# A change to a kernel

A Trainium2 kernel in Tile for eight cores. Each change is traced through the code before it is run; then its result is given, and at the end why.

## The inputs

From the reference program:

~~~python
kernel_name = 'mk_vit_tower_d1_tok_img1024_r4_7b8331'
~~~

The reference program's inputs, by name, type and shape, before any split over the cores:

~~~text
x: bfloat16 [8, 512, 256, 4]
L0_tok_weight: bfloat16 [256, 4]
L0_tok_weighted_sum: bfloat16 [256, 256]
L0_attn_qkv_w: bfloat16 [768, 256]
L0_attn_qkv_b: bfloat16 [768]
L0_attn_out_w: bfloat16 [256, 256]
L0_attn_out_b: bfloat16 [256]
L0_ffn_Wg: bfloat16 [256, 8]
L0_ffn_bg: bfloat16 [8]
L0_ffn_W1: bfloat16 [8, 256, 1024]
L0_ffn_b1: bfloat16 [8, 1024]
L0_ffn_W2: bfloat16 [8, 1024, 256]
L0_ffn_b2: bfloat16 [8, 256]
~~~

## The kernel

This version passes the check below.

~~~python
import re as re_
import numpy as np
from contextlib import ExitStack
from concourse import mybir, bass
from concourse.masks import make_identity
FP = mybir.dt.float32
FR = mybir.dt.float32r
BF = mybir.dt.bfloat16
I32 = mybir.dt.int32
AF = mybir.ActivationFunctionType
OP = mybir.AluOpType
AX = mybir.AxisListType
ET = mybir.EngineType
P = 128
S, D, H, HD, E, HID = 512, 256, 16, 16, 8, 1024
NT = S // P
SHUF = [HD] * 32
def input_shard_spec():
    return {"x": (("core_a", "core_b", "hbm"), None, None, None)}
def rope_tables():
    pos = np.arange(S, dtype=np.float32)
    freqs = np.arange(HD // 2, dtype=np.float32)
    inv = (1.0 / np.power(np.float32(2500.0), freqs / np.float32(HD // 2))).astype(np.float32)
    th = pos[:, None] * inv[None, :]
    c, s = np.cos(th), np.sin(th)
    tab = np.stack([np.concatenate([c, c], axis=1), np.concatenate([-s, s], axis=1)], axis=1).astype(np.float32)
    return np.ascontiguousarray(tab.reshape(NT, P, 2 * HD).transpose(1, 0, 2))
LOG = []
NID = None
class Buf:
    def __init__(self, key, make, allowed=None):
        self.key, self.make, self.allowed, self.users, self.slot, self.t = key, make, allowed, 0, None, None
        self.lock, self.owner = 0.0, None
class Op:
    def __init__(self, eng, fn, deps, use, cls):
        self.eng = eng
        self.fn, self.deps, self.use, self.cls = fn, deps, use, cls
        self.succ, self.nd, self.ready, self.path = [], 0, 0.0, 0.0
class Graph:
    LAT = 110.0
    gap, fill, start, ahead = 20, 270, 0.0, False
    hold, step = 0.0, 1.0
    def __init__(self, slots, filler=None, filler_cls=0, fast=False):
        self.ops, self.slots, self.filler, self.filler_cls, self.fast = [], slots, filler, filler_cls, fast
    def op(self, eng, fn, deps=(), use=(), cls=0):
        o = Op(eng, fn, [d for d in deps if d is not None], list(use), cls)
        for b in o.use:
            b.users += 1
        self.ops.append(o)
        return o
    def at(self, ns):
        o = Op({}, None, [], [], 0)
        o.ready = ns
        self.ops.append(o)
        return o
    def wanted(self, o, e, now, running, avail):
        for q in avail if self.ahead else ():
            if now < q.ready < now + self.hold * o.eng[e] and q.cls >= o.cls + self.step:
                if min(q.eng, key=lambda k: q.eng[k]) == e:
                    return True
        for t, r in running:
            w = t + self.LAT - now
            if w < self.hold * o.eng[e]:
                for q in r.succ:
                    if q.cls >= o.cls + self.step and q.nd == 1 and min(q.eng, key=lambda k: q.eng[k]) == e:
                        return True
        return False
    def emit(self):
        for o in self.ops:
            o.nd = len(o.deps)
            for d in o.deps:
                d.succ.append(o)
        for o in reversed(self.ops):
            tail = max((s.path for s in o.succ), default=0.0)
            o.path = tail + (min(o.eng.values()) if o.eng else 0.0) + self.LAT
        free = {k: list(range(n)) for k, n in self.slots.items()}
        busy = {}
        events = []
        avail = []
        def done(o, t):
            for s in o.succ:
                s.nd -= 1
                s.ready = max(s.ready, t + self.LAT)
                if s.nd == 0:
                    avail.append(s)
        for o in self.ops:
            if not o.eng:
                done(o, o.ready)
            elif o.nd == 0 and not o.deps:
                avail.append(o)
        now, left = 0.0, sum(1 for o in self.ops if o.eng)
        tick, ns, fast = [0, 0.0], 0.0, self.fast
        def pe_time(ns):
            nonlocal fast
            w = int(now // 3410)
            if w != tick[0]:
                fast = tick[1] >= 1610 and w == tick[0] + 1
                tick[0], tick[1] = w, 0.0
            tick[1] += ns
            return ns if fast else ns * 1.6
        busy["PE"] = self.start
        running, locks = [], []
        nfill = sum(1 for o in self.ops if o.eng and o.cls >= self.filler_cls)
        while left:
            progress = True
            while progress:
                progress = False
                cand = [o for o in avail if o.ready <= now]
                cand.sort(key=lambda o: (-o.cls, -o.path))
                for o in cand:
                    engs = [e for e in o.eng if busy.get(e, 0.0) <= now]
                    engs = [e for e in engs if all(b.lock <= now or b.owner == e for b in o.use if b.key == "b")]
                    if not engs:
                        continue
                    new = [b for b in o.use if b.slot is None]
                    took = []
                    for b in new:
                        f = free[b.key]
                        g = next((g for g in (b.allowed or [(i,) for i in f]) if all(i in f for i in g)), None)
                        if g is None:
                            break
                        for i in g:
                            f.remove(i)
                        took.append((b, g))
                    if len(took) < len(new):
                        for b, g in took:
                            free[b.key].extend(g)
                        continue
                    e = min(engs, key=lambda q: o.eng[q])
                    if self.hold and e != "PE" and self.wanted(o, e, now, running, avail):
                        for b, g in took:
                            free[b.key].extend(g)
                        continue
                    for b, g in took:
                        b.slot = g
                        b.t = b.make(g[0])
                    n0 = NID()
                    o.fn(e)
                    LOG.append((now, e, o.eng[e], n0, NID(), o.cls))
                    busy[e] = now + (pe_time(o.eng[e]) if e == "PE" else o.eng[e])
                    running.append((busy[e], o))
                    locks.append(busy[e] + self.LAT)
                    for b in o.use:
                        b.lock, b.owner = busy[e] + self.LAT, e
                    avail.remove(o)
                    left -= 1
                    nfill -= o.cls >= self.filler_cls
                    progress = True
            locks = [t for t in locks if t > now]
            nxt = [t for t, _ in running] + [o.ready for o in avail if o.ready > now] + locks
            nxt += [b for b in busy.values() if b > now]
            assert nxt, "no operation can start"
            if self.filler and nfill and busy.get("PE", 0.0) <= now and min(nxt) - now > self.gap:
                if free["b"]:
                    self.filler(free["b"][-1])
                    busy["PE"] = now + pe_time(self.fill)
            now = min(nxt + [b for b in busy.values() if b > now])
            for r in [r for r in running if r[0] <= now]:
                running.remove(r)
                o = r[1]
                for b in o.use:
                    b.users -= 1
                    if b.users == 0:
                        free[b.key].extend(b.slot)
                done(o, r[0])
        return now
def kernel(tc, ins, outs):
    nc = tc.nc
    global NID
    def NID():
        return int(re_.findall(r'\d+', nc.get_next_instruction_name())[0])
    x = ins["x"]
    out = outs[0]
    pe, dve, act, pool_e, sp = nc.tensor, nc.vector, nc.scalar, nc.gpsimd, nc.sync
    with ExitStack() as ctx:
        const = ctx.enter_context(tc.sbuf_pool(name="const", bufs=1))
        big = ctx.enter_context(tc.sbuf_pool(name="big", bufs=1))
        stx = ExitStack()
        ps = ctx.enter_context(tc.psum_pool(name="ps", bufs=1))
        PS = ps.tile([P, 8, 512], FP, name="PS")
        stp = stx.enter_context(tc.sbuf_pool(name="stp", bufs=1))
        ctx.enter_context(tc.manual_schedule(engines={ET.PE, ET.Activation, ET.DVE, ET.Pool}))
        def pview(i, shape, dt):
            if len(shape) == 3 and shape[1:] == [2, 512]:
                return PS[:, i:i + 2, :]
            v = PS[:, i, :]
            v = v if dt == FP else v.bitcast(dt)
            n = int(np.prod(shape[1:]))
            return v[:, 0:n] if len(shape) == 2 else v[:, 0:n].rearrange("p (a b) -> p a b", b=shape[2])
        def bank(slots, shape, dt):
            return Buf("b", lambda i: pview(i, shape, dt), slots)
        ONE = {k: [(i,) for i in v] for k, v in {"p": (7, 6, 5, 4, 3, 2, 1, 0), "f": (4, 5, 6, 7), "f2": (4, 5, 6, 7, 0, 1, 2, 3)}.items()}
        ONE["s"] = [(0, 1), (2, 3)]
        def sbuf(pool, key, shape, dt):
            return Buf(key, lambda s: pool.tile(shape, dt, tag=f"{key}_{s}", name=f"{key}_{s}", bufs=1))
        def cp(e, o, i):
            if e == "ACT":
                act.copy(out=o, in_=i)
            elif e == "DVE":
                dve.tensor_copy(o, i)
            else:
                pool_e.tensor_copy(o, i)
        warm_in = const.tile([P, 512], BF, name="warm_in")
        dve.memset(warm_in[:], 0.0)
        eps = const.tile([P, 1], FP, name="eps")
        dve.memset(eps[:], 1e-5)
        ident = const.tile([P, P], BF, name="ident")
        make_identity(nc, ident[:])
        act.preload_act_table_set("natural_log_exp_and_others")
        ws_nat = stp.tile([P, 2, D], BF, name="ws_nat")
        wbc = stp.tile([P, D, 4], BF, name="wbc")
        xs = [stp.tile([P, 1024], BF, name=f"x{t}") for t in range(NT)]
        qkvw_nat = stp.tile([P, 6, D], BF, name="qkvw_nat")
        tabs = stp.tile([P, NT, 2 * HD], FP, name="tabs")
        tabb = stp.tile([P, NT, 2 * HD], BF, name="tabb")
        qkvb = stp.tile([P, 768], BF, name="qkvb")
        qkvbp = stp.tile([P, 512], BF, name="qkvbp")
        ones = stp.tile([P, P], BF, name="ones")
        dve.memset(qkvb[:], 0.0)
        dve.memset(qkvbp[:], 0.0)
        dve.memset(ones[:], 1.0)
        def load_x(t):
            sp.dma_start(out=xs[t][:], in_=x[0, t * P:(t + 1) * P, :, :].rearrange("p i d -> p (i d)"))
        sp.dma_start(out=ws_nat[:], in_=ins["L0_tok_weighted_sum"][:].rearrange("(h p) i -> p h i", p=P))
        act.dma_start(out=wbc[:].rearrange("p o d -> p (o d)"),
                      in_=ins["L0_tok_weight"][:].rearrange("o d -> (o d)").unsqueeze(0).to_broadcast([P, 4 * D]))
        load_x(0)
        act.dma_start(out=qkvb[0:1, :], in_=ins["L0_attn_qkv_b"][:].unsqueeze(0))
        act.dma_start(out=tabs[:], in_=nc.inline_tensor(rope_tables(), name="rope_tab")[:, :, :])
        act.dma_start(out=qkvw_nat[:], in_=ins["L0_attn_qkv_w"][:].rearrange("(c p) d -> p c d", p=P))
        load_x(1)
        load_x(2)
        load_x(3)
        w1s, w2s = [], []
        for e in range(E):
            w1 = big.tile([P, 2, HID], BF, name=f"w1_{e}")
            sp.dma_start(out=w1[:], in_=ins["L0_ffn_W1"][e].rearrange("(k p) h -> p k h", p=P))
            w2 = big.tile([P, 8, D], BF, name=f"w2_{e}")
            sp.dma_start(out=w2[:], in_=ins["L0_ffn_W2"][e].rearrange("(k p) d -> p k d", p=P))
            w1s.append(w1)
            w2s.append(w2)
        qT = big.tile([P, 4, S], BF, name="qT")
        kT = big.tile([P, 4, S], BF, name="kT")
        vv = big.tile([P, NT, H, 32], BF, name="vv")
        h_sb = big.tile([P, NT, D], FR, name="h_sb")
        onT = big.tile([P, 4, S], FR, name="onT")
        x2T = big.tile([P, 2, S], BF, name="x2T")
        PT = big.tile([P, 4, NT, 4, P], BF, name="PT")
        wts = big.tile([P, NT, E], FP, name="wts")
        acc = big.tile([P, NT, D], FP, name="acc")
        rsc = stp.tile([P, 2 * H], FP, name="rsc")
        pool_e.memset(rsc[:, 0:H], 0.25 * 1024.0)
        pool_e.memset(rsc[:, H:2 * H], 1024.0)
        pads = [stp.tile([P, 2 * H, 32], BF, name=f"pad{i}") for i in range(NT)]
        chk = stp.tile([P, NT, 2 * H], FP, name="chk")
        wsT = stp.tile([P, 2, D], BF, name="wsT")
        weff = stp.tile([P, 4, 2, D], FR, name="weff")
        qkvT = stp.tile([P, 2, 768], BF, name="qkvT")
        outw_nat = const.tile([P, 2, D], BF, name="outw_nat")
        outb_nat = const.tile([P, 2], BF, name="outb_nat")
        wg = const.tile([P, 2, E], BF, name="wg")
        bgb = const.tile([P, E], BF, name="bgb")
        b1_nat = const.tile([64, P], BF, name="b1_nat")
        b2p = const.tile([P, D], BF, name="b2p")
        wpads = [const.tile([P, P], BF, name=f"wpad{t}") for t in range(NT)]
        ident_r = const.tile([P, P], FR, name="ident_r")
        outw_pad = const.tile([P, 2, H, 32], BF, name="outw_pad")
        outwT = const.tile([P, 4, D], FR, name="outwT")
        wgr = const.tile([P, 2, E], FR, name="wgr")
        b1T = const.tile([P, 64], FP, name="b1T")
        bad = const.tile([1, 1], I32, name="bad")
        G = Graph({"b": 8, "xT": 4, "xn": 2, "xnT": 2, "sq": 2, "qs": 2, "ra": 2, "rb": 2, "sm": 12}, lambda i: filler(i), -99)
        CK = 1.9
        G.gap, G.fill, G.hold, G.step, G.start = 60, 140, 0.5, 0.3, 700.0
        def filler(i):
            n = 512 if G.fill > 200 else 256
            pe.matmul(PS[:, i, 0:n], lhsT=warm_in[:, 0:P], rhs=warm_in[:, 0:n], start=True, stop=True)
        def pbank(shape, dt):
            return bank(ONE["p"], shape, dt)
        t_ws, t_w, t_qw, t_tab, t_qb = G.at(3650), G.at(4400), G.at(7050), G.at(5900), G.at(5100)
        t_x = [G.at(v) for v in (4850, 5850, 7850, 8650)]
        t_pool = G.at(11000)
        def pool_op(ns, f, deps=(), cls=0):
            return G.op({"POOL": ns}, lambda e: f(), deps, (), cls)
        def mk_pad(i):
            pool_e.memset(pads[i][:], 0.0)
            pool_e.memset(pads[i][:, 0:H, HD:HD + 1], -0.25)
            pool_e.memset(pads[i][:, H:2 * H, HD:HD + 2], 1.0)
        o_pads = [pool_op(1140, lambda i=i: mk_pad(i), cls=9 - i) for i in range(2)]
        o_pads += [pool_op(1140, lambda i=i: mk_pad(i), cls=6 - i) for i in range(2, 4)]
        o_vv = pool_op(1740, lambda: pool_e.memset(vv[:], 1.0), cls=5)
        def pool_dma(f):
            with nc.allow_non_contiguous_dma(reason="small constants"):
                f()
        def late_loads():
            pool_dma(lambda: (
                pool_e.dma_start(out=outw_nat[:], in_=ins["L0_attn_out_w"][:].rearrange("(c p) d -> p c d", p=P)),
                pool_e.dma_start(out=outb_nat[:], in_=ins["L0_attn_out_b"][:].rearrange("(c p) -> p c", p=P)),
                pool_e.dma_start(out=b1_nat[:], in_=ins["L0_ffn_b1"][:].rearrange("e (h p) -> (e h) p", p=P))))
        def late_loads2():
            pool_e.memset(b2p[:], 0.0)
            pool_e.dma_start(out=wg[:], in_=ins["L0_ffn_Wg"][:].rearrange("(k p) e -> p k e", p=P))
            pool_e.dma_start(out=bgb[:], in_=ins["L0_ffn_bg"][:].unsqueeze(0).to_broadcast([P, E]))
            pool_e.dma_start(out=b2p[0:E, :], in_=ins["L0_ffn_b2"][:])
        o_ll = pool_op(1800, late_loads, cls=3)
        o_ll2 = pool_op(1800, late_loads2, cls=2)
        def late_sets():
            pool_e.memset(outw_pad[:], 0.0)
            for t in range(NT):
                pool_e.memset(wpads[t][:], 0.0)
        o_ls = pool_op(1400, late_sets, cls=-1)
        t_ll = G.at(24000)
        def late_pool():
            pool_e.tensor_copy(outw_pad[:, :, :, 0:HD], outw_nat[:].rearrange("p c (h d) -> p c h d", d=HD))
            pool_e.tensor_copy(outw_pad[:, :, 0, HD], outb_nat[:])
        o_lp = pool_op(700, late_pool, [o_ls, o_ll, t_ll], cls=-1)
        wsb = pbank([P, 2, D], BF)
        def f_ws(e):
            for ih in range(2):
                for oh in range(2):
                    pe.transpose(wsb.t[:, ih, oh * P:(oh + 1) * P], ws_nat[:, oh, ih * P:(ih + 1) * P], ident[:])
        o_ws = G.op({"PE": 430}, f_ws, [t_ws], [wsb], cls=9)
        o_wsT = G.op({"ACT": 478, "DVE": 331}, lambda e: cp(e, wsT[:], wsb.t[:]), [o_ws], [wsb], cls=9)
        def f_weff(e, d):
            eng = dve if e == "DVE" else pool_e
            eng.tensor_tensor(weff[:, d, :, :], wsT[:], wbc[:, :, d].unsqueeze(1).to_broadcast([P, 2, D]), op=OP.mult)
        o_weff = [G.op({"DVE": 602, "POOL": 1120}, lambda e, d=d: f_weff(e, d), [o_wsT, t_w], cls=8)
                  for d in range(4)]
        o_qkvT, o_vT = [], []
        o_qb = G.op({"POOL": 700}, lambda e: pool_e.tensor_copy(
            qkvbp[0:1, :].rearrange("p (h two d) -> p h two d", two=2, d=HD // 2),
            qkvb[0:1, 0:512].rearrange("p (h d two) -> p h two d", two=2, d=HD // 2)), [t_qb], [], 7)
        for k in range(2):
            b = pbank([P, 768], BF)
            def f_qt(e, k=k, b=b):
                for c in range(6):
                    pe.transpose(b.t[:, c * P:(c + 1) * P], qkvw_nat[:, c, k * P:(k + 1) * P], ident[:])
            o = G.op({"PE": 768 / CK}, f_qt, [t_qw], [b])
            def f_cq(e, k=k, b=b):
                cp(e, qkvT[:, k, 0:512].rearrange("p (h two d) -> p h two d", two=2, d=HD // 2),
                   b.t[:, 0:512].rearrange("p (h d two) -> p h two d", two=2, d=HD // 2))
            o_qkvT.append(G.op({"ACT": 478, "DVE": 598}, f_cq, [o], [b]))
            o_vT.append(G.op({"ACT": 264, "DVE": 200}, lambda e, k=k, b=b: cp(e, qkvT[:, k, 512:768], b.t[:, 512:768]), [o], [b]))
        def ln(src_fn, deps, use, cls=0, g=None, bn_cost=540):
            g = g or G
            b6 = sbuf(smp[0], "sm", [P, 10], FP)
            def f_bn(e):
                dve.bn_stats(b6.t[:, 0:6], src_fn())
                dve.bn_aggr(b6.t[:, 6:8], b6.t[:, 0:6])
            def f_rs(e):
                act.activation(b6.t[:, 8:9], b6.t[:, 7:8], AF.Ln, bias=eps[:])
                act.activation(b6.t[:, 8:9], b6.t[:, 8:9], AF.Exp, scale=-0.5)
            o1 = g.op({"DVE": bn_cost}, f_bn, deps, list(use) + [b6], cls)
            o2 = g.op({"ACT": 430}, f_rs, [o1], [b6], cls)
            return b6, o2
        o_tab = G.op({"POOL": 250}, lambda e: pool_e.tensor_copy(tabb[:], tabs[:]), [t_tab], [], 7)
        smp = [stp]
        o_h, o_v, o_qT, o_kT, o_chk = [], [], [], [], []
        for t in range(NT):
            c = 4 - t
            xb, hb = [pbank([P, 4, P], BF) for _ in range(2)], pbank([P, D], FP)
            xT = sbuf(stp, "xT", [P, 8, P], FR)
            xv = xs[t][:].rearrange("p (ih i d) -> p d ih i", ih=2, d=4)
            def f_xt(e, i, xb=xb, xv=xv):
                for d in range(2):
                    for ih in range(2):
                        pe.transpose(xb[i].t[:, d * 2 + ih, :], xv[:, 2 * i + d, ih, :], ident[:])
            o2 = []
            for i in range(2):
                o1 = G.op({"PE": 512 / CK}, lambda e, i=i, f_xt=f_xt: f_xt(e, i), [t_x[t]], [xb[i]], c)
                o2.append(G.op({"ACT": 478, "DVE": 598}, lambda e, i=i, xb=xb, xT=xT: cp(
                    e, xT.t[:, 4 * i:4 * i + 4, :], xb[i].t[:]), [o1], [xb[i], xT], c))
            def f_h(e, i, xT=xT, hb=hb):
                for n in range(4 * i, 4 * i + 4):
                    pe.matmul(hb.t[:], lhsT=xT.t[:, n, :], rhs=weff[:, n // 2, n % 2, :], start=n == 0, stop=n == 7)
            o3 = None
            for i in range(2):
                o3 = G.op({"PE": 1024 / CK}, lambda e, i=i, f_h=f_h: f_h(e, i),
                          [o2[i], o3] + o_weff[2 * i:2 * i + 2], [xT, hb], c)
            st, o_rs = ln(lambda hb=hb: hb.t[:], [o3], [hb], c)
            o_h.append(G.op({"ACT": 264, "DVE": 331}, lambda e, t=t, hb=hb: cp(e, h_sb[:, t, :], hb.t[:]), [o3], [hb], -1))
            xn = sbuf(stp, "xn", [P, D], BF)
            o4 = G.op({"DVE": 452}, lambda e, xn=xn, hb=hb, st=st: dve.tensor_scalar(
                xn.t[:], hb.t[:], st.t[:, 6:7], st.t[:, 8:9], op0=OP.subtract, op1=OP.mult), [o_rs], [xn, hb, st], c)
            xnb, xnT = pbank([P, 2, P], BF), sbuf(stp, "xnT", [P, 2, P], BF)
            def f_xnt(e, xnb=xnb, xn=xn):
                for k in range(2):
                    pe.transpose(xnb.t[:, k, :], xn.t[:, k * P:(k + 1) * P], ident[:])
            o5 = G.op({"PE": 256 / CK}, f_xnt, [o4], [xnb, xn], c)
            o6 = G.op({"ACT": 264, "DVE": 200}, lambda e, xnT=xnT, xnb=xnb: cp(e, xnT.t[:], xnb.t[:]), [o5], [xnb, xnT], c)
            qb, vb = pbank([P, 512], FP), pbank([P, D], FP)
            def f_qk(e, qb=qb, xnT=xnT):
                pe.matmul(qb.t[:], lhsT=ones[:], rhs=qkvbp[:], start=True, stop=False)
                for k in range(2):
                    pe.matmul(qb.t[:], lhsT=xnT.t[:, k, :], rhs=qkvT[:, k, 0:512], start=False, stop=k == 1)
            def f_v(e, vb=vb, xnT=xnT):
                pe.matmul(vb.t[:], lhsT=ones[:], rhs=qkvb[:, 512:768], start=True, stop=False)
                for k in range(2):
                    pe.matmul(vb.t[:], lhsT=xnT.t[:, k, :], rhs=qkvT[:, k, 512:768], start=False, stop=k == 1)
            o7 = G.op({"PE": 1536 / CK}, f_qk, [o6, o_qb] + o_qkvT, [qb, xnT], c)
            o8 = G.op({"PE": 768 / CK}, f_v, [o6, t_qb] + o_vT, [vb, xnT], c - 1)
            o_v.append(G.op({"ACT": 264, "DVE": 331}, lambda e, t=t, vb=vb: cp(
                e, vv[:, t, :, 0:HD], vb.t[:].rearrange("p (h d) -> p h d", d=HD)), [o8, o_vv], [vb], 0.4))
            sq = sbuf(stp, "sq", [P, 2 * H, HD], FP)
            qs, ra, rb = [sbuf(stp, k, [P, 2 * H, HD], BF) for k in ("qs", "ra", "rb")]
            o8 = G.op({"ACT": 478}, lambda e, qs=qs, qb=qb: act.copy(
                out=qs.t[:].rearrange("p h d -> p (h d)"), in_=qb.t[:]), [o7], [qs, qb], c + 0.2)
            o9 = G.op({"ACT": 478}, lambda e, sq=sq, qb=qb: act.activation(
                sq.t[:].rearrange("p h d -> p (h d)"), qb.t[:], AF.Square), [o7], [sq, qb], c)
            sn = sbuf(stp, "sn", [P, 2, 2 * H], FP)
            def f_red(e, sq=sq, sn=sn):
                dve.tensor_reduce(sn.t[:, 0, :], sq.t[:], axis=AX.X, op=OP.add)
                dve.tensor_scalar(sn.t[:, 1, :], sn.t[:, 0, :], 1e-24, None, op0=OP.max)
            def f_rn(e, sn=sn):
                act.activation(sn.t[:, 1, :], sn.t[:, 1, :], AF.Ln, scale=float(2 ** 20))
                act.activation(sn.t[:, 1, :], sn.t[:, 1, :], AF.Exp, scale=-0.5)
            o10 = G.op({"DVE": 810}, f_red, [o9], [sq, sn], c)
            o11 = G.op({"ACT": 390}, f_rn, [o10], [sn], c)
            def f_rope(e, t=t, qs=qs, ra=ra, rb=rb):
                q = HD // 2
                for par in range(2):
                    dve.tensor_tensor(rb.t[:, :, par * q:par * q + q], qs.t[:, :, q - par * q:2 * q - par * q],
                                      tabb[:, t, HD + par * q:HD + par * q + q].unsqueeze(1).to_broadcast([P, 2 * H, q]), op=OP.mult)
                dve.tensor_tensor(ra.t[:], qs.t[:], tabb[:, t, 0:HD].unsqueeze(1).to_broadcast([P, 2 * H, HD]), op=OP.mult)
                dve.tensor_tensor(ra.t[:], ra.t[:], rb.t[:], op=OP.add)
            o13 = G.op({"DVE": 1200}, f_rope, [o8, o_tab], [qs, ra, rb], c)
            def f_chk(e, t=t, sn=sn):
                pool_e.tensor_tensor(chk[:, t, :], sn.t[:, 0, :], sn.t[:, 1, :], op=OP.mult)
                pool_e.tensor_tensor(chk[:, t, :], chk[:, t, :], sn.t[:, 1, :], op=OP.mult)
            def f_pad(e, t=t, sn=sn, ra=ra):
                eng = dve if e == "DVE" else pool_e
                eng.tensor_tensor(sn.t[:, 0, :], sn.t[:, 1, :], rsc[:], op=OP.mult)
                eng.tensor_tensor(pads[t][:, :, 0:HD], ra.t[:], sn.t[:, 0, :].unsqueeze(2).to_broadcast([P, 2 * H, HD]),
                                  op=OP.mult)
            o_chk.append(G.op({"POOL": 420}, f_chk, [o11], [sn], c + 1))
            o14 = G.op({"DVE": 720, "POOL": 1210} if t < 2 else {"DVE": 720}, f_pad, [o11, o13, o_pads[t], o_chk[-1]], [sn, ra], c)
            tsl = slice(t * P, (t + 1) * P)
            for i, dst, lst in ((1, kT, o_kT), (0, qT, o_qT)):
                cq = c if i or t == 0 else 0.3
                tb = pbank([P, 4, P], BF)
                def f_pt(e, t=t, i=i, tb=tb):
                    pdf = pads[t][:].rearrange("p h d -> p (h d)")
                    for g in range(4):
                        pe.transpose(tb.t[:, g, :], pdf[:, (4 * i + g) * P:(4 * i + g + 1) * P], ident[:])
                o15 = G.op({"PE": 512 / CK}, f_pt, [o14], [tb], cq)
                lst.append(G.op({"DVE": 331, "ACT": 478}, lambda e, tsl=tsl, dst=dst, tb=tb: cp(
                    e, dst[:, :, tsl], tb.t[:]), [o15], [tb], cq))
        G.slots["sn"] = 3
        for c in range(2):
            b = pbank([P, 4, P], BF)
            def f_ow(e, c=c, b=b):
                for g in range(4):
                    pe.transpose(b.t[:, g, :], outw_pad[:, c, 4 * g:4 * g + 4, :].rearrange("p h d -> p (h d)"), ident[:])
            o = G.op({"PE": 512 / CK}, f_ow, [o_lp], [b], -0.6)
            (G.op({"DVE": 598}, lambda e, c=c, b=b: cp(e, outwT[:, :, c * P:(c + 1) * P], b.t[:]),
                               [o], [b], -0.6))
        b1b = pbank([P, 64], BF)
        o = G.op({"PE": 60}, lambda e: pe.transpose(b1b.t[:], b1_nat[:], ident[0:64, 0:64]), [t_ll], [b1b], -0.6)
        G.op({"DVE": 135}, lambda e: dve.tensor_copy(b1T[:], b1b.t[:]), [o], [b1b], -0.6)
        (G.op({"DVE": 80}, lambda e: dve.tensor_copy(wgr[:], wg[:]), [t_ll], [], -0.6))
        o_idr = G.op({"DVE": 135}, lambda e: dve.tensor_copy(ident_r[:], ident[:]), [t_pool], [], 0)
        def e_score0(kt, js, sbs):
            for g in range(4):
                for n, j in enumerate(js):
                    r = slice(32 * j, 32 * j + 32)
                    pe.matmul(sbs[n][:, g * P:(g + 1) * P], lhsT=kT[r, g, kt * P:(kt + 1) * P], rhs=qT[r, g, 0:P],
                              start=True, stop=True)
        o_sc, o_exp = [], []
        for kt in range(NT):
            for js in ((0, 1), (2, 3)):
                sb = bank([(0, 1), (2, 3), (4, 5), (6, 7)], [P, 2, 512], FP)
                ce = 0.9 if kt == 3 else 0.6
                o = G.op({"PE": 560}, lambda e, kt=kt, js=js, sb=sb: e_score0(kt, js, [sb.t[:, n, :] for n in range(2)]),
                         [o_kT[kt], o_qT[0]], [sb], ce)
                o_sc.append(o)
                o_exp.append(G.op({"ACT": 904}, lambda e, kt=kt, js=js, sb=sb: act.activation(
                    PT[:, js[0]:js[0] + 2, kt, :, :].rearrange("p j g q -> p j (g q)"), sb.t[:], AF.Exp), [o], [sb], ce))
        cm = const.tile([P, 1], FR, name="cm")
        c1 = const.tile([1, 1], FP, name="c1")
        cb = pbank([P, P], FR)
        o = G.op({"DVE": 210}, lambda e: dve.tensor_reduce(
            cm[:].bitcast(FP), chk[:].rearrange("p t h -> p (t h)"), axis=AX.X, op=OP.max), o_chk, [], 0.8)
        o = G.op({"PE": 100}, lambda e: pe.transpose(cb.t[0:1, :], cm[:], ident_r[:]), [o, o_idr], [cb], 0.8)
        def f_bad(e):
            dve.tensor_reduce(c1[:], cb.t[0:1, :].bitcast(FP), axis=AX.X, op=OP.max)
            dve.tensor_scalar(bad[:], c1[:], float(1.5 / 2 ** 20), None, op0=OP.is_gt)
        o_bad = G.op({"DVE": 330}, f_bad, [o], [cb], 0.8)
        regs = nc.alloc_registers("bad_norm", [ET.PE, ET.DVE, ET.Activation])
        rh = {h.engine: h for h in regs.handles}
        G.op({"PE": 2100}, lambda e: pe.reg_load(rh[ET.PE], bad[0:1, 0:1]), [o_bad] + o_sc, [], -9)
        G.op({"DVE": 2100}, lambda e: dve.reg_load(rh[ET.DVE], bad[0:1, 0:1]), [o_bad] + o_qT + o_kT, [], -9)
        G.op({"ACT": 1200}, lambda e: act.reg_load(rh[ET.Activation], bad[0:1, 0:1]), [o_bad] + o_exp[:-1], [], -9)
        print("part 1", G.emit()); L1 = list(LOG); LOG.clear()
        stx.close()
        mx = const.tile([P, NT, H], FP, name="mx")
        pad2 = const.tile([P, H, 32], BF, name="pad2")
        with tc.If(regs):
            fbs = [pview(j, [P, S], FP) for j in range(4)]
            qp = pview(4, [P, 4, P], BF)
            step = tc.alloc_semaphore("true_max")
            with tc.tile_critical(name="true_max", sync_engine=ET.DVE):
                n = 0
                def run(eng, f):
                    nonlocal n
                    eng.wait_ge(step, n)
                    for ins_ in f():
                        ins_.then_inc(step, 1)
                        n += 1
                run(dve, lambda: [dve.memset(pad2[:], 0.0)])
                for t in range(NT):
                    tsl = slice(t * P, (t + 1) * P)
                    for g in range(4):
                        run(pe, lambda: [pe.matmul(
                            fbs[j], lhsT=qT[32 * j:32 * j + 32, g, tsl], rhs=kT[32 * j:32 * j + 32, g, :],
                            start=True, stop=True) for j in range(4)])
                        run(dve, lambda: [dve.tensor_reduce(
                            mx[:, t, g * 4 + j:g * 4 + j + 1], fbs[j][:], axis=AX.X, op=OP.max) for j in range(4)])
                    run(dve, lambda: [dve.tensor_scalar(pad2[:, :, HD + 1], mx[:, t, :], -1.0, None, op0=OP.mult)])
                    pdf = pad2[:].rearrange("p h d -> p (h d)")
                    run(pe, lambda: [pe.transpose(qp[:, g, :], pdf[:, g * P:(g + 1) * P], ident[:]) for g in range(4)])
                    run(dve, lambda: [dve.tensor_tensor(qT[:, :, tsl], qT[:, :, tsl], qp[:], op=OP.add)])
                for kt in range(NT):
                    for g in range(4):
                        run(pe, lambda: [pe.matmul(
                            fbs[j][:, g * P:(g + 1) * P], lhsT=kT[32 * j:32 * j + 32, g, kt * P:(kt + 1) * P],
                            rhs=qT[32 * j:32 * j + 32, g, 0:P], start=True, stop=True) for j in range(4)])
                    run(act, lambda: [act.activation(
                        PT[:, j, kt, :, :].rearrange("p g q -> p (g q)"), fbs[j], AF.Exp) for j in range(4)])
        at = ctx.enter_context(tc.sbuf_pool(name="at", bufs=1, reuse_waits="tile"))
        smp[0] = at
        G = Graph({"b": 8, "sm": 6, "xf": 2, "xr": 4, "wT": 2, "pr": 2, "pt0": 8, "den": 3, "h1": 4}, filler, 17.2)
        G.gap, G.fill, G.hold, G.step, G.ahead = 60, 140, 0.5, 1.4, True
        CK = 1.95
        def pbk(key, shape, dt):
            return bank(ONE[key], [P, 2, 512] if key == "s" else shape, dt)
        def e_score(g, js, kts, q0, C, sp_):
            for i, kt in enumerate(kts):
                for n, j in enumerate(js):
                    r = slice(32 * j, 32 * j + 32)
                    pe.matmul(sp_[:, n, i * C:(i + 1) * C], lhsT=kT[r, g, kt * P:(kt + 1) * P], rhs=qT[r, g, q0:q0 + C],
                              start=True, stop=True)
        def e_pv(g, C, pts, ob):
            for kt in range(NT):
                for j in range(4):
                    pe.matmul(ob[32 * j:32 * j + 32, :], lhsT=vv[:, kt, g * 4 + j, :], rhs=pts[j][:, kt, :],
                              start=kt == 0, stop=kt == NT - 1)
        def norm(g, q0, C, ob, o, cls):
            den = sbuf(at, "den", [P, 2, C], FP)
            def f_rec(e):
                act.activation(den.t[:], den.t[:], AF.Ln)
                act.activation(den.t[:], den.t[:], AF.Exp, scale=-1.0)
            o = G.op({"DVE": 331}, lambda e: dve.stream_shuffle(den.t[:], ob.t[:], SHUF), [o], [ob, den], cls)
            o = G.op({"ACT": 760}, f_rec, [o], [den], cls + 0.4)
            return G.op({"DVE": 331}, lambda e: dve.tensor_tensor(
                onT[:, g:g + 2, q0:q0 + C], ob.t[:], den.t[:], op=OP.mult), [o], [ob, den], cls)
        def attend(g0, q0, C, per, pkey, deps, cls, pcls):
            ob = pbk("f", [P, 2, C], FP)
            for g in (g0, g0 + 1):
                pts = [sbuf(at, pkey, [P, 2, NT, C], BF) for _ in range(2)]
                exps = []
                for k0 in range(0, NT, per):
                    for i, js in enumerate(((0, 1), (2, 3))):
                        sb, pt, w = pbk("s", None, None), pts[i], per * C
                        o = G.op({"PE": 60 + 2 * per * C / 1.95 / 2}, lambda e, js=js, sb=sb, k0=k0, g=g: e_score(
                            g, js, range(k0, k0 + per), q0, C, sb.t), deps, [sb], pcls)
                        exps.append(G.op({"ACT": 2 * w / 1.2 + 51}, lambda e, sb=sb, pt=pt, k0=k0, w=w: act.activation(
                            pt.t[:, :, k0:k0 + per, :].rearrange("p j k c -> p j (k c)"), sb.t[:, :, 0:w], AF.Exp),
                            [o], [sb, pt], cls))
                if g == g0:
                    pts0, exps0 = pts, exps
            o_pv = G.op({"PE": 2 * (120 + 4 * C / 1.95)}, lambda e: [e_pv(
                g, C, [p_[j // 2].t[:, j % 2, :, :] for j in range(4)], ob.t[:, n, :]) for n, (g, p_) in enumerate(
                ((g0, pts0), (g0 + 1, pts)))], exps0 + exps, pts0 + pts + [ob], pcls)
            return norm(g0, q0, C, ob, o_pv, cls)
        def attend0(g0):
            ob = pbk("f", [P, 2, P], FP)
            o = G.op({"PE": 375 + (g0 > 0) * 800}, lambda e: [e_pv(
                g, P, [PT[:, j, :, g, :] for j in range(4)], ob.t[:, g - g0, :]) for g in (g0, g0 + 1)], [], [ob], 20)
            return norm(g0, 0, P, ob, o, 20)
        def post(t, deps, cls, cls2):
            pj = pbk("f", [P, D], FP)
            def f_pj(e):
                pe.matmul(pj.t[:], lhsT=ident_r[:], rhs=h_sb[:, t, :], start=True, stop=False)
                for g in range(4):
                    pe.matmul(pj.t[:], lhsT=onT[:, g, t * P:(t + 1) * P], rhs=outwT[:, g, :], start=False, stop=g == 3)
            o_pj = G.op({"PE": 1280 / CK}, f_pj, deps, [pj], cls)
            st, o = ln(lambda: pj.t[:], [o_pj], [pj], cls, G)
            xf, xb = sbuf(at, "xf", [P, D], FR), pbk("f", [P, 2, P], FR)
            o = G.op({"DVE": 452}, lambda e: dve.tensor_scalar(
                xf.t[:], pj.t[:], st.t[:, 6:7], st.t[:, 8:9], op0=OP.subtract, op1=OP.mult), [o], [xf, st, pj], cls)
            def f_x2(e):
                for k in range(2):
                    pe.transpose(xb.t[:, k, :], xf.t[:, k * P:(k + 1) * P], ident_r[:])
            o = G.op({"PE": 256 / CK}, f_x2, [o], [xf, xb], cls)
            xr = sbuf(at, "xr", [P, 2, P], FR)
            o_x = G.op({"DVE": 331, "ACT": 264}, lambda e: cp(e, x2T[:, :, t * P:(t + 1) * P], xb.t[:].bitcast(FP)), [o], [xb], cls)
            o = G.op({"DVE": 331, "ACT": 264}, lambda e: cp(e, xr.t[:], xb.t[:].bitcast(FP)), [o], [xb, xr], cls2)
            o_h2 = G.op({"DVE": 331, "ACT": 264}, lambda e: cp(e, acc[:, t, :], pj.t[:]), [o_pj], [pj], cls2)
            gb, pr = pbk("f", [P, E], FP), sbuf(at, "pr", [P, E], FP)
            def f_g(e):
                pe.matmul(gb.t[:], lhsT=ident[:], rhs=bgb[:], start=True, stop=False)
                for k in range(2):
                    pe.matmul(gb.t[:], lhsT=xr.t[:, k, :], rhs=wgr[:, k, :], start=False, stop=k == 1)
            o = G.op({"PE": 200}, f_g, [o], [xr, gb], cls2)
            o = G.op({"ACT": 100}, lambda e: act.activation(pr.t[:], gb.t[:], AF.Exp, scale=-1.0), [o], [gb, pr], cls2)
            def f_w(e):
                dve.tensor_scalar(pr.t[:], pr.t[:], 1.0, None, op0=OP.add)
                dve.reciprocal(pr.t[:], pr.t[:])
                dve.scalar_tensor_tensor(wts[:, t, :], in0=pr.t[:], scalar=0.5, in1=pr.t[:], op0=OP.is_gt, op1=OP.mult)
                dve.tensor_copy(wpads[t][:, 0:E], wts[:, t, :])
            o = G.op({"DVE": 850}, f_w, [o], [pr], cls2)
            wb, bb, wT = pbk("f", [P, P], BF), pbk("f", [P, D], FP), sbuf(at, "wT", [P, P], BF)
            o = G.op({"PE": 90}, lambda e: pe.transpose(wb.t[:], wpads[t][:], ident[:]), [o], [wb], cls2)
            o = G.op({"DVE": 150, "ACT": 160}, lambda e: cp(e, wT.t[:], wb.t[:]), [o], [wb, wT], cls2)
            o = G.op({"PE": 256 / CK}, lambda e: pe.matmul(bb.t[:], lhsT=wT.t[:], rhs=b2p[:], start=True, stop=True), [o], [wT, bb], cls2)
            o = G.op({"DVE": 331}, lambda e: dve.tensor_tensor(acc[:, t, :], acc[:, t, :], bb.t[:], op=OP.add), [o, o_h2], [bb], cls2)
            return o_x, o
        def relu(e, o, i, bias):
            if e == "ACT":
                act.activation(o, i, AF.Relu, bias=bias)
            else:
                dve.tensor_scalar(o, i, bias, 0.0, op0=OP.add, op1=OP.max)
        def experts(toks, es, deps_x, acc_op, cls, key, hkey, mine=None):
            C, x0 = len(toks) * P, toks[0] * P
            pb = 512 // C
            last = dict(acc_op)
            for e_ in es:
                hT = sbuf(at, hkey, [P, 8, C], BF)
                rel = []
                for h0 in range(0, 8, pb):
                    f = pbk(key, [P, pb, C], FP)
                    def f_m1(e, e_=e_, h0=h0, f=f):
                        for i in range(pb):
                            for k in range(2):
                                pe.matmul(f.t[:, i, :], lhsT=w1s[e_][:, k, (h0 + i) * P:(h0 + i + 1) * P],
                                          rhs=x2T[:, k, x0:x0 + C], start=k == 0, stop=k == 1)
                    o = G.op({"PE": 2 * pb * C / CK}, f_m1, deps_x, [f, hT], cls)
                    def f_relu(e, f=f, h0=h0, hT=hT, e_=e_):
                        for i in range(pb):
                            relu(e, hT.t[:, h0 + i, :], f.t[:, i, :], b1T[:, e_ * 8 + h0 + i:e_ * 8 + h0 + i + 1])
                    cost = {"ACT": pb * (C / 1.2 + 145), "DVE": pb * (C / 0.96 + 125)}
                    rel.append(G.op(cost, f_relu, [o], [f, hT], cls))
                for q, t in enumerate(toks):
                    y = pbk(key, [P, D], FP)
                    def f_m2(e, q=q, y=y, hT=hT, e_=e_):
                        for ht in range(8):
                            pe.matmul(y.t[:], lhsT=hT.t[:, ht, q * P:(q + 1) * P], rhs=w2s[e_][:, ht, :],
                                      start=ht == 0, stop=ht == 7)
                    o = G.op({"PE": 2048 / CK}, f_m2, rel, [y, hT], cls)
                    last[t] = G.op({"DVE": 400}, lambda e, t=t, y=y, e_=e_: dve.scalar_tensor_tensor(
                        mine[:] if mine is not None and e_ == E - 1 else acc[:, t, :], in0=y.t[:], scalar=wts[:, t, e_:e_ + 1], in1=acc[:, t, :], op0=OP.mult, op1=OP.add),
                        [o, last[t]], [y], cls)
            return last
        def gather(t):
            every = at.tile([P, 8, D], BF, name=f"every{t}")
            with tc.collective(replica_groups=[list(range(8))], shared_outs=[every[:]], sems=1) as cc:
                (recv,) = cc.sems
                cc.remote_dma_broadcast_einops(every[:], mine[t][:], remote_sem=recv, repeat="R p f -> S p R f")
                cc.wait_inc(recv, 16, acquire=[every[:]])
            sp.dma_start(out=out[:, t * P:(t + 1) * P, :].rearrange("r p f -> p r f"), in_=every[:])
        mine = [at.tile([P, D], BF, name=f"mine{t}") for t in range(NT)]
        for t in range(NT):
            ca, cf = (20, 18, 16, 14)[t], (17, 15, 13, 11)[t]
            o_on = [attend(g, t * P, P, NT, "pt0", [], ca, 20 - 0.5 * t) if t else attend0(g) for g in (0, 2)]
            o_x, o_a = post(t, o_on, ca + 0.5, cf + 0.5)
            last = experts([t], range(E), [o_x], {t: o_a}, cf, "f" if t < 2 else "f2", "h1", mine[t])
            G.op({"POOL": 1}, lambda e, t=t: gather(t), [last[t]], [], cf)
        print("part 2", G.emit()); import zlib, base64; print("LOGZ", base64.b64encode(zlib.compress("\n".join("%.0f %s %.0f %s %s %s" % l for l in (LOG)).encode(), 9)).decode())
~~~

## The check

Each version is built for the chip and then run in the instruction-level simulator with its race detector on. The run must end, and the outputs must be finite and agree with the reference within bounds. A version can fail by a data race, a semaphore race, a deadlock, NaN or inf, wrong values, a read of memory that it has not written, or a refusal by the build. The simulator fills memory that was never written with NaN and refuses most reads of bytes that still belong to an earlier tile. Tile gives a tile its slot at its first write; tiles of one tag take their slots in the order in which the code first writes them, while other ready work may be reordered; a deadlock over slots is found when the kernel is built. The race detector takes semaphore waits and drains, with what follows from them, as order. Queue order serves between TensorE's matmuls and transposes, except in the row-tile case below; on another engine it does not order a compute instruction's write after an earlier compute instruction's read, whatever the distance. It also counts as data races, when nothing orders them, two engines on one PSUM bank and 32-partition quadrant, reads included; two matmuls from different row tiles of one tiling mode into one bank and quadrant; and two Pool instructions in which different Q7 cores both read or both write the same 16 partitions, the cores being counted from each operand's start partition. A wait on an engine's compute instruction covers its earlier compute instructions. Most reads of SBUF or PSUM bytes last written under another tensor's name are refused, padding included.

## Change 1, to the kernel above

~~~diff
--- before.py
+++ after.py
@@ -528,7 +528,7 @@
                         PT[:, j, kt, :, :].rearrange("p g q -> p (g q)"), fbs[j], AF.Exp) for j in range(4)])
         at = ctx.enter_context(tc.sbuf_pool(name="at", bufs=1, reuse_waits="tile"))
         smp[0] = at
-        G = Graph({"b": 8, "sm": 6, "xf": 2, "xr": 4, "wT": 2, "pr": 2, "pt0": 8, "den": 3, "h1": 4}, filler, 17.2)
+        G = Graph({"b": 8, "sm": 6, "xf": 2, "xr": 4, "wT": 2, "pr": 2, "pt0": 4, "den": 3, "h1": 4}, filler, 17.2)
         G.gap, G.fill, G.hold, G.step, G.ahead = 60, 140, 0.5, 1.4, True
         CK = 1.95
         def pbk(key, shape, dt):
@@ -555,22 +555,25 @@
                 onT[:, g:g + 2, q0:q0 + C], ob.t[:], den.t[:], op=OP.mult), [o], [ob, den], cls)
         def attend(g0, q0, C, per, pkey, deps, cls, pcls):
             ob = pbk("f", [P, 2, C], FP)
+            both, exps = [], []
             for g in (g0, g0 + 1):
-                pts = [sbuf(at, pkey, [P, 2, NT, C], BF) for _ in range(2)]
-                exps = []
-                for k0 in range(0, NT, per):
-                    for i, js in enumerate(((0, 1), (2, 3))):
-                        sb, pt, w = pbk("s", None, None), pts[i], per * C
-                        o = G.op({"PE": 60 + 2 * per * C / 1.95 / 2}, lambda e, js=js, sb=sb, k0=k0, g=g: e_score(
-                            g, js, range(k0, k0 + per), q0, C, sb.t), deps, [sb], pcls)
-                        exps.append(G.op({"ACT": 2 * w / 1.2 + 51}, lambda e, sb=sb, pt=pt, k0=k0, w=w: act.activation(
-                            pt.t[:, :, k0:k0 + per, :].rearrange("p j k c -> p j (k c)"), sb.t[:, :, 0:w], AF.Exp),
-                            [o], [sb, pt], cls))
-                if g == g0:
-                    pts0, exps0 = pts, exps
-            o_pv = G.op({"PE": 2 * (120 + 4 * C / 1.95)}, lambda e: [e_pv(
-                g, C, [p_[j // 2].t[:, j % 2, :, :] for j in range(4)], ob.t[:, n, :]) for n, (g, p_) in enumerate(
-                ((g0, pts0), (g0 + 1, pts)))], exps0 + exps, pts0 + pts + [ob], pcls)
+                pt = sbuf(at, pkey, [P, NT, 4, C], BF)
+                both.append((g, pt))
+                for k0 in range(0, NT, 2):
+                    sb = pbk("s", None, None)
+                    def f_sc(e, sb=sb, k0=k0, g=g):
+                        for i in range(2):
+                            for j in range(4):
+                                r = slice(32 * j, 32 * j + 32)
+                                pe.matmul(sb.t[:, i, j * C:(j + 1) * C], lhsT=kT[r, g, (k0 + i) * P:(k0 + i + 1) * P],
+                                          rhs=qT[r, g, q0:q0 + C], start=True, stop=True)
+                    o = G.op({"PE": 60 + 2 * C / 1.95}, f_sc, deps, [sb], pcls)
+                    exps.append(G.op({"ACT": 904}, lambda e, sb=sb, pt=pt, k0=k0: act.activation(
+                        pt.t[:, k0:k0 + 2, :, :].rearrange("p k j c -> p (k j c)"), sb.t[:].rearrange("p a b -> p (a b)"),
+                        AF.Exp), [o], [sb, pt], cls))
+            o_pv = G.op({"PE": 2 * (60 + 4 * C / 1.95)}, lambda e: [e_pv(
+                g, C, [p_.t[:, :, j, :] for j in range(4)], ob.t[:, n, :]) for n, (g, p_) in enumerate(both)],
+                exps, [p_ for _, p_ in both] + [ob], pcls)
             return norm(g0, q0, C, ob, o_pv, cls)
         def attend0(g0):
             ob = pbk("f", [P, 2, P], FP)
~~~

### Trace

Step 1. The hunks, in order.
- Hunk 1: the part 2 `Graph` changes its slot count from `"pt0": 8` to `"pt0": 4`. Pool `at` is touched through tags `pt0_0` to `pt0_3`.
- Hunk 2, tiles: in `attend`, two tiles per head group of shape `[P, 2, NT, C]` become one tile `[P, NT, 4, C]`, kept in `both`.
- Hunk 2, scores: `e_score` with `js` pairs is replaced by `f_sc`, which writes all four `j` of key tiles `k0` and `k0 + 1` into one `"s"` bank pair, at `sb.t[:, i, j * C:(j + 1) * C]`.
- Hunk 2, exp: one flat 1024-element activation replaces the 3-D one.
- Hunk 2, PV: `e_pv` takes `p_.t[:, :, j, :]`; its cost and dependency list are rewritten.
- No explicit semaphore is touched.

Step 2. Space for `pt0`. Old: 8 slots of 2·4·128·2 = 2048 bytes, 16384 bytes per partition. New: 4 slots of 4·4·128·2 = 4096 bytes, also 16384. The pool does not grow.

Step 3. Can four slots leave the `Graph` stuck at `assert nxt, "no operation can start"`? Each `attend` needs two `pt0` slots, so two calls fill all four. The score operations have `deps` = `[]`, so all are available at the start. They sort by `(-o.cls, -o.path)`, with `pcls` 19.5, 19.0 and 18.5 for t = 1, 2, 3. Both calls of one t have equal paths, and the sort is stable, so they go in list order: g = 0, 1, then 2, 3. The exps have class 18, 16 and 14, so token tile 1 takes its slots first. A score of t = 2 may take an `"s"` pair early and its exp then lacks a `pt0` slot. By then every score of t = 1 has been issued, so its exps can finish, its `o_pv` runs in an `"f"` bank, and slots return. The old ratio was four of eight per call, the same half. No stall appears from the printed lines.

Step 4. Shapes of the score buffer. `pbk("s", None, None)` passes `[P, 2, 512]`, and `pview` returns `PS[:, i:i + 2, :]` for it. With C = 128, `j * C:(j + 1) * C` runs 0:128, 128:256, 256:384, 384:512 in bank `i`. Each matmul writes 128 fp32 columns over 128 partitions and stays inside one bank. All eight regions of a pair are filled before the exp, so the exp reads nothing unwritten.

Step 5. Layout of the exp. The input `"p a b -> p (a b)"` has flat index i·512 + j·128 + c. The output `pt.t[:, k0:k0 + 2, :, :]`, flattened as `(k j c)`, has the same index with k = k0 + i. For k0 = 0, the element i = 1, j = 3, c = 5 lands in `pt[:, 1, 3, 5]`; for k0 = 2 it lands in `pt[:, 3, 3, 5]`. Then `e_pv` uses `pts[j][:, kt, :]` with `pts[j]` = `p_.t[:, :, j, :]`, which is `pt[:, kt, j, :]`. Index and meaning agree, so values are not mixed. ScalarE may read PSUM and write SBUF in bf16, so the operands are legal.

Step 6. Closures. `f_sc` binds `sb`, `k0` and `g` as defaults; the exp binds `sb`, `pt` and `k0`. The PV lambda walks `both`, a list made afresh in each `attend` call. The exps of both groups sit in the one list `exps`, four in all, and `o_pv` depends on all of them. Nothing late-bound goes wrong.

Step 7. Which row tiles write which bank? Take t = 1, g = 0, k0 = 0, and suppose the slot is banks (0, 1). The loop emits, for i = 0:
- j = 0: `lhsT=kT[0:32, 0, 0:128]`, `rhs=qT[0:32, 0, 128:256]`, output bank 0, columns 0:128, partitions 0 to 127.
- j = 1: `kT[32:64, ...]`, output bank 0, columns 128:256, partitions 0 to 127.
- j = 2 and j = 3: partitions 64:96 and 96:128 as operands, bank 0, columns 256:384 and 384:512.

For i = 1 the same four go to bank 1. The contraction is 32 rows, starting at 0, 32, 64 and 96, so the four matmuls occupy four different row tiles of one tiling mode (32 rows by 128 columns). All four outputs cover every quadrant of the one bank.

Step 8. Do disjoint columns save it? The Trainium skill's PSUM page says that different row tiles may not access one PSUM bank at the same time, that software must synchronise them, and that the guard is by bank and quadrant, not by address. It reports the collision error for such writes at four or more fp32 columns per matmul. Here each matmul has 128 columns, so disjoint columns do not help.

Step 9. Does anything order j = 0 before j = 1? Between the two `pe.matmul` calls there is no other instruction, no drain and no semaphore wait; they are adjacent in one function on one queue. The dependency tracking gives two TensorE instructions of one tensor queue order only, and all banks are the single tile `PS`. The skill's TensorE page describes matmuls in different row groups running concurrently, starting about 4 ns apart, so queue order does not keep them apart. The check says likewise that queue order serves except across row tiles. The suspicion stands: j = 0 and j = 1 conflict on bank 0, all quadrants.

Step 10. What did the removed block do differently? `e_score` wrote `sp_[:, n, ...]` with n the position of `j` in its pair, so row tiles 0 and 1 went to separate banks of the pair, as 2 and 3 did. Within one bank only `i` changed, with the same row tile. A later pair reusing the bank came after the exp that read it, so the release through ScalarE ordered the row tiles. `e_score0` keeps that form with `sbs[n]`, and the `tc.If` block gives each j its own `fbs[j]`. The one-bank-per-row-tile arrangement is what the new loop drops.

Step 11. Remaining places. In `e_pv`, outputs `ob[32 * j:32 * j + 32, :]` are column tiles in different quadrants with a full 128-row contraction, so no row tiles differ there. Repeated `start=True` in one bank clears only written-bits, and every score matmul is a complete group, so finished columns keep their data. Reuse of an `"s"` pair still follows the exp's read.

Step 12. Weighing. Space, slots, shapes, layout and written-before-read all close. One fault remains, and it is met on every schedule, since the four matmuls are adjacent in one function for every `attend` call: different row tiles write one bank and quadrant with nothing between them. The build has no printed reason to refuse, so the forecast is that the race detector stops the run at the first `f_sc`, on the j = 0 and j = 1 matmuls.

Verdict before the run: it fails with a data race (chance of passing: 4 in 100).

### Result

The version failed with a data race.

~~~text
concourse.bass_interp.WorkerRaceCondition: Worker process crashed during simulation: 1 (exit code 1), 2 (exit code 1), 3 (exit code 1), 4 (exit code 1), 5 (exit code 1), 6 (exit code 1), 7 (exit code 1), 8 (exit code 1)
Worker 1 raised bass_rust.PsumBankConflict: PSUM bank conflict (core 0): PE WRITE(PS_103) and the earlier PE WRITE(PS_103) both use PSUM bank 0, partitions 0-31, and nothing orders them: the earlier instruction is PE instruction #627 and engine PE is only synchronized with PE instructions through #495. PSUM collision: two Tensor Engine matmuls from different row tiles (stationary operands at SBUF partitions 0 and 32, tiling mode 32x128) write the same PSUM bank quadrant (partitions 0-127 and 0-127) without ordering. The PE array runs different row tiles of one tiling mode concurrently; on trn2 [cut]
Prior Instruction I-1377 :  PE Matmult out=[dt.float32@PS_103_set:[[4096, 128], [1, 128]]] in=[dt.bfloat16@qT_175_set+128:[[2048, 32], [1, 128]], dt.bfloat16@kT_176_set:[[2048, 32], [1, 128]]] start_tensor_calc=True stop_tensor_calc=True tile_size=(32, 128) tile_position=(0, 0) ldweights=False  layer=timed_kernel
Current Instruction I-1378 :  PE Matmult out=[dt.float32@PS_103_set+128:[[4096, 128], [1, 128]]] in=[dt.bfloat16@qT_175_set+65664:[[2048, 32], [1, 128]], dt.bfloat16@kT_176_set+65536:[[2048, 32], [1, 128]]] start_tensor_calc=True stop_tensor_calc=True tile_size=(32, 128) tile_position=(32, 0) ldweights=False  layer=timed_kernel
Prior Instruction Traceback:
File "kernel.py", line 671, in kernel
print("part 2", G.emit()); import zlib, base64; print("LOGZ", base64.b64encode(zlib.compress("\n".join("%.0f %s %.0f %s %s %s" % l for l in (LOG)).encode(), 9)).decode())
File "kernel.py", line 138, in emit
o.fn(e)
File "kernel.py", line 568, in f_sc
pe.matmul(
~~~

## Trying a fix

Steps 7 to 9 found this fault: I-1377 (kT partition 0, columns from 0) and I-1378 (partition 32, `+128`) are j = 0 and j = 1 of `f_sc` in bank 0. A repair can give each row tile of an operation its own bank, so that j selects the bank.

~~~diff
--- before.py
+++ after.py
@@ -558,20 +558,16 @@
             both, exps = [], []
             for g in (g0, g0 + 1):
-                pt = sbuf(at, pkey, [P, NT, 4, C], BF)
+                pt = sbuf(at, pkey, [P, 4, NT, C], BF)
                 both.append((g, pt))
-                for k0 in range(0, NT, 2):
+                for js in ((0, 1), (2, 3)):
                     sb = pbk("s", None, None)
-                    def f_sc(e, sb=sb, k0=k0, g=g):
-                        for i in range(2):
-                            for j in range(4):
-                                r = slice(32 * j, 32 * j + 32)
-                                pe.matmul(sb.t[:, i, j * C:(j + 1) * C], lhsT=kT[r, g, (k0 + i) * P:(k0 + i + 1) * P],
-                                          rhs=qT[r, g, q0:q0 + C], start=True, stop=True)
-                    o = G.op({"PE": 60 + 2 * C / 1.95}, f_sc, deps, [sb], pcls)
-                    exps.append(G.op({"ACT": 904}, lambda e, sb=sb, pt=pt, k0=k0: act.activation(
-                        pt.t[:, k0:k0 + 2, :, :].rearrange("p k j c -> p (k j c)"), sb.t[:].rearrange("p a b -> p (a b)"),
+                    def f_sc(e, sb=sb, js=js, g=g):
+                        e_score(g, js, range(NT), q0, C, sb.t)
+                    o = G.op({"PE": 60 + 4 * C / 1.95}, f_sc, deps, [sb], pcls)
+                    exps.append(G.op({"ACT": 904}, lambda e, sb=sb, pt=pt, js=js: act.activation(
+                        pt.t[:, js[0]:js[0] + 2, :, :].rearrange("p j k c -> p (j k c)"), sb.t[:].rearrange("p a b -> p (a b)"),
                         AF.Exp), [o], [sb, pt], cls))
             o_pv = G.op({"PE": 2 * (60 + 4 * C / 1.95)}, lambda e: [e_pv(
-                g, C, [p_.t[:, :, j, :] for j in range(4)], ob.t[:, n, :]) for n, (g, p_) in enumerate(both)],
+                g, C, [p_.t[:, j, :, :] for j in range(4)], ob.t[:, n, :]) for n, (g, p_) in enumerate(both)],
                 exps, [p_ for _, p_ in both] + [ob], pcls)
             return norm(g0, q0, C, ob, o_pv, cls)
~~~

Each bank of a pair now holds one j over four key tiles, 4 · 128 = 512 columns, and the exp stands between two row tiles that reuse it. The merged tile, the flat exp of 1024 elements and four slots of 4096 bytes stay. Scores, exp and `e_pv` agree on the (j, k, c) layout. The remaining risk is the altered schedule: a slot held too long, or a fault the first one hid. Both look small. Chance of passing: 91 in 100.

The patched version was refused by the build.

~~~text
[INTERNAL_ERROR] [NCC_INLA001] Unhandled exception with message: === BIR verification failed ===
Reason: Instruction output is consumed by FP32r matmult I-934 but is not rounded to FP32r
Instruction: I-924
Opcode: TensorReduce
Instruction Source: (TensorReduce: I-924)Source Kernel "test_kernel:timed_kernel"File "kernel.py",line 481
~~~

### A second try, on top of the first

The bank conflict no longer shows, and the build now reports another fault. Its verifier says that TensorReduce I-924, from line 481, feeds the FP32r matmult I-934 without being rounded to FP32r. Only one reduce writes an FR tile: `dve.tensor_reduce` writes `cm[:].bitcast(FP)`, though `cm` is an FR tile. The next operation, `pe.transpose(cb.t[0:1, :], cm[:], ident_r[:])`, reads it as FR; that is likely I-934. Neither the change nor the first patch touched these lines, and the message does not say why the refusal shows only now. This repair puts an instruction with an FR output between them. An FP tile `cmf` takes the maximum and `tensor_copy` writes `cm`, as it already writes `ident_r` and `wgr`. The other FR operands, `xT`, `weff`, `h_sb`, `onT`, `outwT`, `xf` and `xr`, are written without a bitcast output.

~~~diff
--- before.py
+++ after.py
@@ -479,6 +479,9 @@
         c1 = const.tile([1, 1], FP, name="c1")
         cb = pbank([P, P], FR)
-        o = G.op({"DVE": 210}, lambda e: dve.tensor_reduce(
-            cm[:].bitcast(FP), chk[:].rearrange("p t h -> p (t h)"), axis=AX.X, op=OP.max), o_chk, [], 0.8)
+        cmf = const.tile([P, 1], FP, name="cmf")
+        def f_cm(e):
+            dve.tensor_reduce(cmf[:], chk[:].rearrange("p t h -> p (t h)"), axis=AX.X, op=OP.max)
+            dve.tensor_copy(cm[:], cmf[:])
+        o = G.op({"DVE": 210}, f_cm, o_chk, [], 0.8)
         o = G.op({"PE": 100}, lambda e: pe.transpose(cb.t[0:1, :], cm[:], ident_r[:]), [o, o_idr], [cb], 0.8)
         def f_bad(e):
~~~

The producer of `cm` is now a copy with an FR output, the form that every other FR operand has, and the reduce feeds only that copy. Tile orders the two DVE instructions through `cmf`. The tile adds 4 bytes of data per partition. Rounding moves the maximum far less than the margin between 1 and 1.5. The unchanged cost of 210 keeps the order of operations. What remains is that the verifier may name a further instruction, since its late appearance is unexplained. Chance of passing: 77 in 100.

The patched version passed the check.

The run confirms both mends together: one bank per row tile, and an FR output for `cm`. The patched version was not run on a chip. It cures the fault, and keeps one tile per group, the flat exp and four slots. It gives up four row tiles in one operation: the scores are again `e_score` over `js` pairs, as before the change. Its second forecast calls a copy "the form that every other FR operand has"; `weff` and `onT` come from `tensor_tensor`, `xf` from `tensor_scalar`.

## Why change 1 failed

The rule that decides the race is in the message and in the Trainium skill's PSUM page: row tiles of one tiling mode run concurrently and may not write one bank and quadrant unordered. Before the change, `e_score` wrote `sp_[:, n, ...]`, so the two row tiles of a pair had separate banks, and the pair's exp came before any reuse.

The second fault has its own rule, as the build's message puts it: an output such as this TensorReduce's, when an FP32r matmult consumes it, has to be rounded to FP32r by the instruction that writes it. A `bitcast(FP)` on the output hides that type from the reduce. These lines are the same in the kernel that passed, and no printed line explains why the refusal came only with the first patch.

A chip would be harmed by the race too: the page measured error 1004 for such writes at four or more columns, and these have 128. The failing version was not run on a chip.

The trace in hindsight. The forecast was right, by the true cause; steps 7 to 9 decided it and hold. The message names exactly the pair of step 12, j = 0 and j = 1 of the first `f_sc`. Step 10 rightly named what protected the earlier form. Step 12 saw no printed reason for the build to refuse; the bitcast output of `cm` gave one after the first patch, though not for the kernel above, which has the same lines. Steps 2 and 3 are borne out in the patched version, which ran with four `pt0` slots of 4096 bytes. The layout of step 5 was never run to its values; the patched version replaced it by (j, k, c).

To carry over. When matmuls whose stationary operands start at different 32-partition rows are merged into one loop, list the PSUM bank and output quadrants of each: row tiles of one tiling mode that write the same quadrant need separate banks, or a semaphore-ordered step or an explicit drain between them, since disjoint columns and queue order do not help.
